# A change to a kernel

A Trainium2 kernel in raw Bass. Each change is traced through the code before it is run; then its result is given, and at the end why.

## The inputs

From the reference program:

~~~python
kernel_name = 'mk_decoder_postln_d2_seqx_r8_53abc7'
~~~

The reference program's inputs, by name, type and shape:

~~~text
x: float32 [32, 64, 256]
ctx_2048: float32 [32, 64, 256]
L0_attn_Wq: float32 [256, 256]
L0_attn_Wk: float32 [256, 256]
L0_attn_Wv: float32 [256, 256]
L0_attn_Wo: float32 [256, 256]
L0_attn_gamma: float32 [16]
L0_attn_beta: float32 [16]
L0_xattn_q_w: float32 [256, 256]
L0_xattn_q_b: float32 [256]
L0_xattn_k_w: float32 [256, 256]
L0_xattn_k_b: float32 [256]
L0_xattn_v_w: float32 [256, 256]
L0_xattn_v_b: float32 [256]
L0_xattn_k_img_w: float32 [256, 256]
L0_xattn_k_img_b: float32 [256]
L0_xattn_v_img_w: float32 [256, 256]
L0_xattn_v_img_b: float32 [256]
L0_xattn_o_w: float32 [256, 256]
L0_xattn_o_b: float32 [256]
L0_xattn_norm_q_w: float32 [256]
L0_xattn_norm_k_w: float32 [256]
L0_xattn_norm_k_img_w: float32 [256]
L0_ffn_Wg: float32 [16, 256]
L0_ffn_W1: float32 [16, 176, 256]
L0_ffn_W3: float32 [16, 176, 256]
L0_ffn_W2: float32 [16, 256, 176]
L0_ffn_Ws1: float32 [352, 256]
L0_ffn_Ws3: float32 [352, 256]
L0_ffn_Ws2: float32 [256, 352]
L1_attn_Wq: float32 [256, 256]
L1_attn_Wk: float32 [256, 64]
L1_attn_Wv: float32 [256, 64]
L1_attn_Wo: float32 [256, 256]
L1_xattn_Wq: float32 [256, 256]
L1_xattn_Wk: float32 [256, 256]
L1_xattn_Wv: float32 [256, 256]
L1_ffn_rw1: float32 [256, 128]
L1_ffn_rw2: float32 [128, 8]
L1_ffn_w1: float32 [8, 256, 1024]
L1_ffn_b1: float32 [8, 1024]
L1_ffn_w2: float32 [8, 1024, 256]
L1_ffn_b2: float32 [8, 256]
~~~

## The kernel

This version passes the check below. Parts that the changes do not touch are left out, as marked.

~~~python
import concourse.bass as bass
from concourse import mybir
from contextlib import ExitStack
import numpy as np
F32 = mybir.dt.float32
U32 = mybir.dt.uint32
ACT = mybir.ActivationFunctionType
ALU = mybir.AluOpType
AX = mybir.AxisListType.X
BATCH, SEQ, DIM = 32, 64, 256
TOKENS = BATCH * SEQ
P = 128
TILES = TOKENS // P
TG = 4
GROUPS = TILES // TG
GTOK = TG * P
KC = DIM // P
PER = P // SEQ
GSEQ = TG * PER
# ... lines 20 to 23 left out
H16, D16 = 16, 16
# ... lines 25 to 27 left out
class Event:
    def __init__(self, es, nc, name, per, primed=False, step=1, continues=None):
        self.per, self.step, self.primed = per, step, primed
        if continues is None:
            self.sem, self.base = es.enter_context(nc.semaphore(name)), 0
        else:
            assert not primed and not continues.primed and not continues.base
            self.sem, self.base = continues.sem, GROUPS * continues.per * continues.step
    def prime(self, engine):
        engine.sem_inc(self.sem, self.per * self.step)
    def at(self, g, k):
        return g * (self.per * self.step) + (k + 1 + (self.per if self.primed else 0)) * self.step + self.base
class Chain:
    def __init__(self, es, nc, name, per):
        self.sem, self.per, self.k = es.enter_context(nc.semaphore(name)), per, 0
# ... lines 43 to 48 left out
class Steps:
    def __init__(self, sem, k=0):
        self.sem, self.k = sem, k
    def __call__(self, engine, instruction):
        self.k += 1
        instruction.then_inc(self.sem, 1)
        engine.wait_ge(self.sem, self.k)
    def link(self, engine, _, instruction):
        self(engine, instruction)
class Ring:
    def __init__(self, banks, full, emptied, uses):
        self.banks, self.full, self.emptied, self.uses = banks, full, emptied, uses
        self.at = {name: i for i, (name, _) in enumerate(uses)}
        self.next = 0
        assert len(uses) % 2 == 0 and len(self.at) == len(uses) == full.per
    def bank(self, name):
        return self.banks[self.at[name] % 2]
    def rank(self, i):
        return sum(e == self.uses[i][1] for _, e in self.uses[:i])
    def before_fill(self, pe, g, name):
        i = self.at[name]
        assert i == self.next, (name, i, self.next)
        self.next += 1
        e = self.emptied[self.uses[i - 2][1]]
        if i >= 2:
            pe.wait_ge(e.sem, e.at(g, self.rank(i - 2)))
        else:
            pe.wait_ge(e.sem, e.at(g, self.rank(len(self.uses) + i - 2) - e.per))
    def begin(self, name):
        self.next = self.at[name] if name else 0
    def skip(self, engine, count, g, first, end):
# ... lines 80 to 85 stand in the diff
    def wait_filled_before(self, engine, g, name):
        engine.wait_ge(self.full.sem, self.full.at(g, self.at[name] - self.full.per))
    def wait_emptied_before(self, engine, g, name):
        i = self.at[name]
        e = self.emptied[self.uses[i][1]]
        engine.wait_ge(e.sem, e.at(g, self.rank(i) - e.per))
    def wait_full(self, engine, g, name):
        engine.wait_ge(self.full.sem, self.full.at(g, self.at[name]))
    def wait_emptied(self, engine, g, name):
        i = self.at[name]
        e = self.emptied[self.uses[i][1]]
        engine.wait_ge(e.sem, e.at(g, self.rank(i)))
def settle(engine, passed):
    engine.sem_inc(passed, 1)
def heads(ap, h):
    return ap.rearrange("p (h d) -> p h d", h=h)
# ... lines 102 to 104 left out
    last = max(lag for _, lag in stages)
# ... lines 106 to 111 left out
        self.fillers = {}
# ... lines 113 to 129 left out
    def names(self):
        out = []
        for s in range(TG + self.lag + 2):
            out += self.fillers.get(s, [])
            out += [(self.x + n, s - self.lag - k) for n, k in (("otr", 1), ("out", 2)) if 0 <= s - self.lag - k < TG]
        return out
def core_pe(nc, pe, g, c, ring, still, masked, S, OB, weights, turned, values, O, OT, ident, out_product,
            fill=None):
    hc = c.h // KC
    for step in range(TG + c.lag + 2):
# ... lines 140 to 188 left out
        if 0 <= step - c.lag - 1 < TG:
# ... lines 190 to 195 left out
            last.then_inc(ring.full.sem, 1)
        if 0 <= step - c.lag - 2 < TG:
# ... lines 198 to 200 left out
            out_product(ring.bank((c.x + "out", t)), t).then_inc(ring.full.sem, 1)
# ... lines 202 to 217 left out
def core_turned_output(nc, act, g, c, t, ring, OT):
# ... lines 219 to 227 left out
    nc.scalar.activation(dst, src, ACT.Copy).then_inc(ring.emptied["A"].sem, 1)
# ... lines 229 to 238 left out
def masks_dve(nc, g, dst, src, hm, c):
    for b in range(c.nb):
        mask_bank(nc, False, dst, src, hm, c, b, range(DVE_MASKS)).then_inc(c.masked.sem, 1)
def masks_act(nc, act, g, ring, last_turned, dst, src, hm, c):
    ring.wait_emptied(act, g, last_turned)
    for b in range(c.nb):
        mask_bank(nc, True, dst, src, hm, c, b, range(DVE_MASKS, 8)).then_inc(c.masked_act.sem, 1)
class Norm:
    def __init__(self, es, nc, fx, x, continues=None):
        self.fx = fx
# ... lines 249 to 259 left out
    def root(self, nc, pool, g, t, mv, rs, neghalf, chain, of=0):
# ... lines 261 to 268 left out
def softmax_scores(nc, dve, g, c, t, S, W, mx, chain, cneg):
    for b in range(2):
        u = 2 * t + b
        dve.wait_ge(c.s_full.sem, c.s_full.at(g, u))
        src, dst = heads(S[u % 4][:], 8), W[:, t % 2, 8 * b:8 * b + 8, :]
        top = mx[:, t, 8 * b:8 * b + 8]
        if cneg is not None:
            chain.link(dve, g, nc.vector.tensor_tensor(dst, src, cneg[:].unsqueeze(1).broadcast_to([P, 8, SEQ]),
                                                       ALU.add))
            src = dst
# ... lines 279 to 285 stand in the diff
                act.wait_ge(c.s_used.sem, c.s_used.at(g, 2 * step + b))
                part = W[:, step % 2, 8 * b:8 * b + 8, :]
                nc.scalar.activation(part, part, ACT.Exp, scale=scale).then_inc(c.p_ready.sem, 1)
        for name in c.fillers.get(step, []):
            empty(*name)
        if 0 <= step - 1 < TG:
            for b in range(2):
                u = 2 * (step - 1) + b
                act.wait_ge(c.pt_full.sem, c.pt_full.at(g, u))
                nc.scalar.activation(WT[:, (step - 1) % 2, 4 * b:4 * b + 4, :],
                                     S[u % 4][:].rearrange("p (j q) -> p j q", j=4),
# ... lines 297 to 302 stand in the diff
                         ACT.Copy).then_inc(ring.emptied["A"].sem, 1)
def turn(nc, pe, g, ring, name, sources, ident):
    for m, src in enumerate(sources):
        last = nc.tensor.transpose(ring.bank(name)[:, m * P:(m + 1) * P], src, ident[:])
    last.then_inc(ring.full.sem, 1)
# ... lines 308 to 310 left out
        last = nc.tensor.matmul(dst, stills[i], movings[i], start=i == 0, stop=i == n - 1)
# ... lines 312 to 314 left out
def layer0(nc, es, io, fx):
    PJ, SB, OB = fx.PJ, fx.SB, fx.OB
    la = Core(es, nc, "la_", H16, D16, True, True)
    xa = Core(es, nc, "xa_", H16, D16, False, True)
# ... lines 319 to 335 stand in the diff
    emptied = {k: ev("emptied" + k, sum(e == k for _, e in uses), True) for k in "AD"}
    ring = Ring(PJ, full, emptied, uses)
    fold = es.enter_context(nc.semaphore("l0_fold"))
    folded = es.enter_context(nc.semaphore("l0_folded"))
# ... lines 340 to 342 left out
    ld_x, ld_xt, ld_c = ev("ld_x", 1, step=16), ev("ld_xt", 1, step=16), ev("ld_c", 1, step=16)
    sq = ev("sq", TG)
    ss = ev("ss", 1)
    root = ev("root", 1)
    qn = ev("qn", TG)
    ssk, ssq = ev("ssk", TG), ev("ssq", TG)
# ... lines 349 to 352 left out
    fx.norms = (ln1, ln2)
    dve_chain = Chain(es, nc, "l0_dve_chain", 33)
    pool_chain = Chain(es, nc, "l0_pool_chain", 4 * TG)
    WLOADS, NLOADS = 4 * 16, 13 * 16
    with ExitStack() as mem:
        def sb(name, shape):
            return mem.enter_context(nc.sbuf_tensor("l0_" + name, shape, F32))
        wqk, wv = sb("wqk", [P, KC, 2 * DIM]), sb("wv", [P, KC, DIM])
        wo, wg = sb("wo", [P, KC, DIM]), sb("wg", [P, KC, E0])
        xwq, xwk, xwv, xwo = (sb("xw" + n, [P, KC, DIM]) for n in "qkvo")
        centre, gcentre = sb("centre", [P, P]), sb("gcentre", [P, P])
        gb, betab, cb = sb("gb", [P, 2]), sb("betab", [P, P]), sb("cb", [P, P])
        qb, kb, vb, ob = sb("qb", [P, DIM]), sb("kb", [P, DIM]), sb("vb", [P, P]), sb("ob", [P, DIM])
        nq, nk = sb("nq", [P, DIM]), sb("nk", [P, DIM])
        XIN, XTIN, CT = sb("XIN", [P, TG, DIM]), sb("XTIN", [P, KC, GTOK]), sb("CT", [P, KC, GTOK])
        X, XT = sb("X", [P, TG, DIM]), sb("XT", [P, KC, GTOK])
        QB, QN = sb("QB", [P, TG, 2 * DIM]), sb("QN", [P, TG, 2 * DIM])
        wnat = QN[:].rearrange("p (n m) o -> p n m o", n=2)[:, :, :, 0:DIM]
        QB2 = sb("QB2", [P, TG, 2 * DIM])
# ... lines 372 to 378 stand in the diff
        s1, s2 = sb("s1", [P, 2 * TG]), sb("s2", [P, 2 * TG])
        st, mv, rs = sb("st", [P, TG, 6]), sb("mv", [P, TG, 2]), sb("rs", [P, TG])
        den, mx = sb("den", [P, TG, H16]), sb("mx", [P, TG, H16])
# ... lines 382 to 388 left out
        with nc.Block() as block:
            @block.sync
            def _(sp):
# ... lines 392 to 400 left out
                def load(g, again):
                    if again:
                        ring.wait_filled_before(sp, g - 1, ("la_v", TG - 1))
                    sp.dma_start(XTIN[:], io["xT"][:, bass.ds(g * GTOK, GTOK)].rearrange(
                        "(m p) t -> p m t", p=P)).then_inc(ld_xt.sem, 16)
                    if again:
                        ring.wait_filled_before(sp, g, ("xa_v", TG - 1))
                    sp.dma_start(CT[:], io["cT"][:, bass.ds(g * GTOK, GTOK)].rearrange(
                        "(m p) t -> p m t", p=P)).then_inc(ld_c.sem, 16)
                    if again:
                        ring.wait_emptied_before(sp, g, ("la_out", TG - 1))
# ... lines 412 to 422 left out
            def _(pool):
                nc.gpsimd.memset(V[:], 0.0)
                nc.gpsimd.memset(V2[:], 0.0).then_inc(zeroed, 1)
                pool.wait_ge(zeroed, 1)
                for a in range(2):
                    half = slice(a * SEQ, (a + 1) * SEQ)
# ... lines 429 to 432 left out
                def roots(g, t, sums, src, dst, done, chain, at):
                    pool.wait_ge(sums.sem, sums.at(g, t))
                    settle(pool, fx.pool_passed)
                    chain.link(pool, at, nc.gpsimd.tensor_scalar(dst, src, 1.0 / DIM, EPS_RMS, ALU.mult, ALU.add))
                    nc.gpsimd.tensor_tensor(dst, dst, fx.neghalf[:, 0:1], ALU.pow).then_inc(done.sem, 1)
# ... lines 438 to 440 left out
                def group(g):
                    for t in range(TG):
                        ln1.root(nc, pool, g, t, mv, rs, fx.neghalf, pool_chain)
                    for t in range(TG):
                        roots(g, t, ssq, s1[:, TG + t:TG + t + 1], s2[:, TG + t:TG + t + 1], qr, pool_chain, g)
                    for t in range(TG):
                        ln2.root(nc, pool, g, t, mv, rs, fx.neghalf, pool_chain)
# ... lines 448 to 453 left out
                group(GROUPS - 1)
            @block.scalar
            def _(act):
# ... lines 457 to 485 stand in the diff
                                act.wait_ge(la.s_used.sem, la.s_used.at(g, step * la.nb + b))
                                part = W[:, step % 2, 8 * b:8 * b + 8, :]
                                nc.scalar.activation(part, part, ACT.Square, scale=0.25).then_inc(la.p_ready.sem, 1)
                        for name, t in la.fillers.get(step, []):
                            if name == "xa_trk":
                                turned(nc, act, g, ring, (name, t), QKT2[:, KC:2 * KC, t * P:(t + 1) * P], KC)
                        if 0 <= step - la.lag - 1 < TG:
                            core_turned_output(nc, act, g, la, step - la.lag - 1, ring, OT)
                    for n, t in xq_steps:
                        if n == "xa_xtr":
                            turned(nc, act, g, ring, (n, t), XT[:, :, t * P:(t + 1) * P], KC)
                        elif n == "xa_q":
                            ring.wait_emptied(act, g, (n, t))
                            nc.scalar.activation(SQ[:, t, 0:DIM], QB2[:, t, 0:DIM], ACT.Square,
                                                 accum_out=s1[:, TG + t:TG + t + 1]).then_inc(ssq.sem, 1)
# ... lines 501 to 507 stand in the diff
                            turned(nc, act, g, ring, (n, t), XT[:, :, t * P:(t + 1) * P], KC)
                    act.wait_ge(ln2.done.sem, ln2.done.at(g, TG - 1))
# ... lines 510 to 524 stand in the diff
            def _(dve):
                dve.wait_ge(fx.ready, fx.READY)
                dve.wait_ge(ld_w, WLOADS)
                nc.vector.tensor_scalar(gcentre[:], centre[:], gb[:, 0:1], None, ALU.mult)
                nc.vector.tensor_scalar(betab[:], fx.ones[:], gb[:, 1:2], None, ALU.mult).then_inc(folded, 1)
                dve.wait_ge(fold, 1)
                nc.vector.tensor_copy(cb[:], OB[0][:, 0:P])
                for n in range(2):
                    for m in range(KC):
                        last = nc.vector.tensor_copy(
                            wqk[:, m, n * DIM:(n + 1) * DIM], SB[2 * n + m][:, 0:DIM])
                last.then_inc(folded, 1)
# ... lines 537 to 566 stand in the diff
                                                ALU.add).then_inc(emptied["D"].sem, 1)
                        ring.wait_emptied(dve, g, (name, t))
# ... lines 569 to 576 stand in the diff
                                u = step * la.nb + b
                                dve.wait_ge(la.s_full.sem, la.s_full.at(g, u))
                                nc.vector.tensor_tensor(W[:, step % 2, 8 * b:8 * b + 8, :], heads(SB[u % 4][:], 8),
                                                        fx.cmask[:].unsqueeze(1).broadcast_to([P, 8, SEQ]),
                                                        ALU.mult).then_inc(la.s_used.sem, 1)
                        for name, t in la.fillers.get(step, []):
                            bank = ring.bank((name, t))
                            if name == "xa_v":
                                ring.wait_full(dve, g, (name, t))
                                for a in range(2):
                                    half = slice(a * SEQ, (a + 1) * SEQ)
# ... lines 588 to 591 left out
                                last.then_inc(emptied["D"].sem, 1)
# ... lines 593 to 608 left out
                    for n, t in xq_steps:
                        if n == "xa_q":
                            ring.wait_full(dve, g, (n, t))
                            nc.vector.tensor_tensor(QB2[:, t, 0:DIM], ring.bank((n, t))[:, 0:DIM], qb[:],
                                                    ALU.add).then_inc(emptied["D"].sem, 1)
                            if t == 0:
                                ring.wait_emptied(dve, g, ("xa_trk", TG - 1))
                            some_masks(KM, QKT2[:, KC:2 * KC], xa, t, range(DVE_MASKS), False)
                        elif n == "xa_trq":
                            dve.wait_ge(qr.sem, qr.at(g, t))
                            nc.vector.scalar_tensor_tensor(out=QB2[:, t, 0:DIM], in0=QB2[:, t, 0:DIM],
                                                           scalar=s2[:, TG + t:TG + t + 1], in1=nq[:],
                                                           op0=ALU.mult, op1=ALU.mult).then_inc(qn2.sem, 1)
# ... lines 622 to 627 stand in the diff
                            t = step - xa.lag - 2
# ... lines 629 to 651 stand in the diff
                pe.wait_ge(fx.ready, fx.READY)
                pe.wait_ge(ld_w, WLOADS)
                pe.wait_ge(folded, 1)
                nc.tensor.matmul(OB[0][:, 0:P], betab[:], centre[:], start=True, stop=True)
# ... lines 656 to 661 left out
                last.then_inc(fold, 1)
                pe.wait_ge(folded, 2)
                pe.wait_ge(ld_n, NLOADS)
                def project(g, name, t, x, w):
# ... lines 666 to 686 stand in the diff
                            pe.wait_ge(kn2.sem, kn2.at(g, t))
                            return turn(nc, pe, g, ring, (name, t),
                                        [QB2[:, t, DIM + m * P:DIM + (m + 1) * P] for m in range(KC)], fx.ident)
                        bank = ring.bank((name, t))
                        for s in range(PER):
                            tok = slice(t * P + s * SEQ, t * P + (s + 1) * SEQ)
                            for a in range(2):
                                last = product(nc, bank[a * SEQ:(a + 1) * SEQ, s * P:(s + 1) * P],
                                               [CT[:, m, tok] for m in range(KC)],
                                               [xwv[:, m, a * P:(a + 1) * P] for m in range(KC)])
                        last.then_inc(full.sem, 1)
                    def out_la(bank, t):
                        return product(nc, bank[:, 0:DIM], chunks(OT, t), [wo[:, m, :] for m in range(KC)])
                    core_pe(nc, pe, g, la, ring, QKT[:, KC:2 * KC], QM, SB, OB, W, None, V, O, OT, fx.ident, out_la,
                            context)
                    for n, t in xq_steps:
                        if n == "xa_q":
                            ring.before_fill(pe, g, (n, t))
                            ring.wait_emptied(pe, g, ("xa_xtr", t))
                            dst = ring.bank((n, t))[:, 0:DIM]
                            product(nc, dst, chunks(XT, t), [xwq[:, m, :] for m in range(KC)]).then_inc(full.sem, 1)
                        else:
                            ring.before_fill(pe, g, (n, t))
                            if n == "xa_xtr":
                                pe.wait_ge(ln1.done.sem, ln1.done.at(g, t))
                                src = X
                            else:
                                pe.wait_ge(qn2.sem, qn2.at(g, t))
# ... lines 715 to 723 stand in the diff
                        if n == "r_xtr":
                            pe.wait_ge(ln2.done.sem, ln2.done.at(g, t))
                            turn(nc, pe, g, ring, (n, t), [X[:, t, m * P:(m + 1) * P] for m in range(KC)], fx.ident)
                        else:
# ... lines 728 to 744 stand in the diff
    def __init__(self, es, nc, mem, kept, x, e, k, groups, slot_tiles, first_tile,
                 row_shift):
        self.e, self.k, self.groups, self.slot_tiles, self.first_tile = e, k, groups, slot_tiles, first_tile
        self.row_shift = row_shift
        sb = lambda n, shape, dt=F32: mem.enter_context(nc.sbuf_tensor(x + n, shape, dt))
# ... lines 750 to 767 left out
        sem = lambda n: es.enter_context(nc.semaphore(x + n))
# ... lines 769 to 771 left out
        self.steps = Steps(sem("steps"))
# ... lines 773 to 869 left out
def tile_pipeline(engine, step, n, split=0, at_split=None):
# ... lines 871 to 882 left out
def moe0(nc, es, io, fx):
# ... lines 884 to 886 left out
    with ExitStack() as mem:
        def sb(name, shape, dt=F32):
            return mem.enter_context(nc.sbuf_tensor("m0_" + name, shape, dt))
        def sem(name):
            return es.enter_context(nc.semaphore("m0_" + name))
# ... lines 892 to 908 left out
        with nc.Block() as block:
            @block.sync
            def _(sp):
# ... lines 912 to 938 left out
            def _(pool):
# ... lines 940 to 948 left out
            def _(act):
                r.on_act(nc, act)
                def rows(j, b):
                    act.wait_ge(t_full, j + 5)
                    nc.scalar.activation(XGT[:, b % 2, :], BT[b % 2][:, 0:KC * P], ACT.Copy).then_inc(t_used, 1)
# ... lines 954 to 975 left out
            def _(dve):
# ... lines 977 to 994 left out
            def _(pe):
# ... lines 996 to 1043 left out
def layer1(nc, es, io, fx):
    PJ, SB, OB = fx.PJ, fx.SB, fx.OB
# ... lines 1046 to 1048 left out
    xq_steps = staggered(("xb_xtr", 0), ("xb_q", 1))
    engine_of = {"xb_out": "D", "sa_out": "D", "r1_logit": "D"}
    sa.fillers = {i: [(n, t), (n, t + 1)] for i, (n, t) in enumerate((n, t) for n in ("xb_k", "xb_v") for t in (0, 2))}
# ... lines 1052 to 1056 left out
    uses = [(n, engine_of.get(n[0], "A")) for n in names]
    def ev(name, per, primed=False, step=1):
        return Event(es, nc, "l1_" + name, per, primed, step)
    full = ev("full", len(uses), True)
    emptied = {k: ev("emptied" + k, sum(e == k for _, e in uses), True) for k in "AD"}
    ring = Ring(PJ, full, emptied, uses)
    zeroed = es.enter_context(nc.semaphore("l1_zeroed"))
    ld_n = es.enter_context(nc.semaphore("l1_ld_n"))
    ld_c = ev("ld_c", 1, step=16)
# ... lines 1066 to 1070 left out
    kn, qn = ev("kn", TG), ev("qn", TG)
    kept_x = ev("kept_x", 1, True, 16)
    ln0, (ln1, ln2) = Norm(es, nc, fx, "l1n0_"), (Norm(es, nc, fx, None, n) for n in fx.norms)
    dve_chain = Chain(es, nc, "l1_dve_chain", 6 + 3 * TG + 2 + 2 * 2 * TG + 2 * TG - 1)
# ... lines 1075 to 1077 left out
    with ExitStack() as mem:
        def sb(name, shape, dt=F32):
            return mem.enter_context(nc.sbuf_tensor("l1_" + name, shape, dt))
        wq, wk, wv, wo = sb("wq", [P, KC, DIM]), sb("wk", [P, KC, DIM]), sb("wv", [P, KC, SEQ]), sb("wo", [P, KC, DIM])
        xwq, xwkv = sb("xwq", [P, KC, DIM]), sb("xwkv", [P, KC, 2 * DIM])
        rw1, rw2 = sb("rw1", [P, KC, P]), sb("rw2", [P, E1])
        XIN, SH, GA = sb("XIN", [P, TG, DIM]), sb("SH", [P, SHARED, TG, DIM]), sb("GA", [P, TG, TOP0, DIM])
        slots, weight = sb("slots", [P, TG, TOP0], U32), sb("weight", [P, TG, TOP0])
        CT, X, XT = sb("CT", [P, KC, GTOK]), sb("X", [P, TG, DIM]), sb("XT", [P, KC, GTOK])
        QKT, KN, QN = sb("QKT", [P, 2 * KC, GTOK]), sb("KN", [P, TG, DIM]), sb("QN", [P, TG, DIM])
        KT, QT = sb("KT", [P, KC, GTOK]), sb("QT", [P, KC, GTOK])
        SQK = QN
        QM = sb("QM", [P, KC, GSEQ, 16, SEQ])
        KM = QM[:].rearrange("p m s h q -> p (m s h q)")[:, 0:KC * GSEQ * 8 * SEQ].rearrange(
            "p (m s h q) -> p m s h q", m=KC, s=GSEQ, h=8)
        W, WT = sb("W", [P, 2, H32, SEQ]), sb("WT", [P, 2, H16 // 2, P])
        VS, VX = sb("VS", [P, TG, PER, 8, 2 * 17]), sb("VX", [P, TG, H32, 2 * 9])
        O, OT, HR = sb("O", [P, 2, DIM]), sb("OT", [P, KC, GTOK]), sb("HR", [P, GTOK])
        SS, R = sb("SS", [P, 2, TG, H32]), sb("R", [P, 2, TG, H32])
# ... lines 1097 to 1100 left out
        SQ = WT[:].rearrange("p a j q -> p (a j q)")[:, 0:TG * DIM].rearrange("p (t o) -> p t o", t=TG)
        WS = W[:, :, 0:H16, :]
        with nc.Block() as block:
            @block.sync
            def _(sp):
# ... lines 1106 to 1118 left out
            def _(pool):
# ... lines 1120 to 1122 left out
                for a in range(2):
                    half = slice(a * SEQ, (a + 1) * SEQ)
# ... lines 1125 to 1159 left out
            def _(act):
# ... lines 1161 to 1163 left out
                with act.Fori(0, GROUPS) as g:
# ... lines 1165 to 1168 left out
                        nc.scalar.activation(squares[:, t, :], src, ACT.Square).then_inc(emptied["A"].sem, 1)
                    def empty(name, t):
# ... lines 1171 to 1173 left out
                        for s in range(PER):
                            half = slice(s * SEQ, (s + 1) * SEQ)
                            last = nc.scalar.activation(VX[half, t, :, s * 9:s * 9 + 8],
                                                        heads(ring.bank((name, t))[half, 0:DIM], H32), ACT.Copy)
                        last.then_inc(emptied["A"].sem, 1)
# ... lines 1179 to 1184 left out
                                                 ACT.Copy).then_inc(emptied["A"].sem, 1)
                    masks_act(nc, act, g, ring, ("sa_k", KC - 1), KM, QKT[:, KC:2 * KC], fx.hm16, sa)
                    for t in range(TG):
                        name = ("sa_v", t)
                        ring.wait_full(act, g, name)
                        for a in range(2):
                            half = slice(a * SEQ, (a + 1) * SEQ)
# ... lines 1192 to 1195 left out
                        last.then_inc(emptied["A"].sem, 1)
# ... lines 1197 to 1203 left out
                    nc.scalar.activation(R[:], SS[:], ACT.Sqrt, bias=fx.epsrms[:, 0:1],
                                         scale=1.0 / D32).then_inc(root.sem, 1)
# ... lines 1206 to 1255 left out
                        nc.vector.tensor_tensor(x, y, x, ALU.add).then_inc(emptied["D"].sem, 1)
# ... lines 1257 to 1304 left out
                                            1.0, None, ALU.mult).then_inc(emptied["D"].sem, 1)
# ... lines 1306 to 1375 left out
def moe1(nc, es, io, fx):
# ... lines 1377 to 1379 left out
    with ExitStack() as kept:
        def keep(name, shape):
            return kept.enter_context(nc.sbuf_tensor("m1_" + name, shape, F32))
        def sem(name):
            return es.enter_context(nc.semaphore("m1_" + name))
        AC, ZB = keep("AC", [P, TILES, E2]), keep("ZB", [P, DIM])
        z_done = sem("z_done")
        with ExitStack() as mem:
            def sb(name, shape):
                return mem.enter_context(nc.sbuf_tensor("m1_" + name, shape, F32))
# ... lines 1390 to 1587 left out
        PAIRS, AHEAD = TILES // 2, 4
# ... lines 1589 to 1597 left out
        with ExitStack() as mem:
            def sb(name, shape):
                return mem.enter_context(nc.sbuf_tensor("fin_" + name, shape, F32))
            X, GA = sb("X", [P, TILES, DIM]), sb("GA", [P, TILES, TOP1, DIM])
# ... lines 1602 to 1679 left out
def decoder(nc, io, stages=3):
    es = ExitStack()
    with es:
        fx = Fixed()
        def sb(name, shape):
            return es.enter_context(nc.sbuf_tensor(name, shape, F32))
        banks = [es.enter_context(nc.psum_tensor(f"bank{i}", [P, 512], F32)) for i in range(8)]
        fx.PJ, fx.SB, fx.OB = banks[0:2], banks[2:6], banks[6:8]
        fx.ident, fx.ones = sb("ident", [P, P]), sb("ones", [P, P])
        fx.cmask = sb("cmask", [P, SEQ])
        fx.cneg = sb("cneg", [P, SEQ])
        fx.hm16 = sb("hm16", [P, 8])
        fx.hm8 = sb("hm8", [P, 16])
        fx.neghalf, fx.epsln, fx.epsrms = sb("neghalf", [P, 1]), sb("epsln", [P, 1]), sb("epsrms", [P, 1])
        fx.NS0 = -(-((TOKENS * TOP0 + E0 * (P - 1)) // P) // 4) * 4
        fx.NS1 = -(-((TOKENS * TOP1 + E1 * (P - 1)) // P) // 4) * 4
        rows = SHARED * TOKENS + fx.NS0 * P
        fx.xs, fx.ys = (nc.dram_tensor(n, (rows, DIM), F32).ap() for n in ("xs", "ys"))
        fx.xs1, fx.ys1 = (nc.dram_tensor(n, (rows, DIM), F32).ap() for n, rows in
                          (("xs1", TOKENS + fx.NS1 * P), ("ys1", fx.NS1 * P)))
        fx.tri = sb("tri", [P, NGRP, NGRP])
        fx.last_first = sb("last_first", [P, E0])
        fx.before = sb("before", [P, P])
        fx.thresholds = sb("thresholds", [P, TILES])
        fx.tile_row = sb("tile_row", [P, fx.NS0])
        fx.zeros = sb("zeros", [P, DIM])
        fx.slots_zeroed = es.enter_context(nc.semaphore("slots_zeroed"))
        fx.slots_zeroed1 = es.enter_context(nc.semaphore("slots_zeroed1"))
        fx.LG, fx.LG1 = sb("LG", [P, TILES, E0]), sb("LG1", [P, TILES, E1])
        (fx.pos0, fx.wt0), (fx.pos1, fx.wt1) = (
            (es.enter_context(nc.sbuf_tensor(n + "pos", [P, TILES, k], U32)), sb(n + "wt", [P, TILES, k]))
            for n, k in (("r0_", TOP0), ("r1_", TOP1)))
        fx.ready = es.enter_context(nc.semaphore("constants"))
        fx.READY = 15 * 16
        fx.dve_passed, fx.pool_passed = (es.enter_context(nc.semaphore(n)) for n in ("dve_passed", "pool_passed"))
# ... lines 1715 to 1779 left out
    both = [np.concatenate([a["L0_ffn_" + n], a["L0_ffn_" + m].reshape(SHARED, I0, DIM)]) for n, m in
            (("W1", "Ws1"), ("W3", "Ws3"))]
# ... lines 1782 to 1805 left out
~~~

## The check

Each version is built for the chip and then run in the instruction-level simulator with its race detector on. The run must end, and the outputs must be finite and agree with the reference within bounds. A version can fail by a data race, a semaphore race, a deadlock, NaN or inf, wrong values, a read of memory that it has not written, or a refusal by the build. The simulator fills memory that was never written with NaN and refuses most reads of bytes that still belong to an earlier tile.

## Change 1, to the kernel above

~~~diff
--- before.py
+++ after.py
@@ -80,6 +80,8 @@
         a, b = self.at[first] if first else 0, self.at[end] if end else len(self.uses)
         before, n = (sum(count is self.full or self.emptied[e] is count for _, e in part)
                      for part in (self.uses[:a], self.uses[a:b]))
+        if n == 0:
+            return
         if a:
             engine.wait_ge(count.sem, count.at(g, before - 1))
         engine.sem_inc(count.sem, n)
@@ -279,7 +281,7 @@
         chain.link(dve, g, nc.vector.tensor_reduce(top, src, AX, ALU.max))
         nc.vector.tensor_tensor(dst, src, top.unsqueeze(2).broadcast_to([P, 8, SEQ]),
                                 ALU.subtract).then_inc(c.s_used.sem, 1)
-def softmax_act(nc, act, g, c, ring, S, W, WT, OT, scale, empty=None):
+def softmax_act(nc, act, g, c, ring, S, W, WT, OT, scale, empty=None, each=None):
     for step in range(TG + c.lag + 1):
         if step < TG:
             for b in range(2):
@@ -297,6 +299,8 @@
                                      ACT.Copy).then_inc(c.pt_used.sem, 1)
         if 0 <= step - c.lag - 1 < TG:
             core_turned_output(nc, act, g, c, step - c.lag - 1, ring, OT)
+        if each is not None:
+            each(step)
 def turned(nc, act, g, ring, name, dst, n):
     ring.wait_full(act, g, name)
     nc.scalar.activation(dst, ring.bank(name)[:, 0:n * P].rearrange("p (m q) -> p m q", m=n),
@@ -319,17 +323,15 @@
     xq_steps = staggered(("xa_xtr", 0), ("xa_q", 1), ("xa_trq", 3))
     fx.linear_core, fx.softmax_core = la, xa
     rt_steps = staggered(("r_xtr", 0), ("r_logit", 1))
-    eng = {"xa_xtr": "A", "xa_q": "D", "xa_trq": "A", "r_xtr": "A", "r_logit": "D"}
     la.values_ahead = 1
     la.fillers = {step: [(n, t), (n, t + 1)] for step, n, t in (
         (0, "xa_v", 0), (1, "xa_v", 2), (2, "xa_trk", 0), (3, "xa_trk", 2))}
-    uses = [(("la_tr", t), "A") for t in range(TG)]
-    core_eng = {"xa_k": "D", "xa_v": "D", "xa_trk": "A", "la_otr": "A", "la_out": "D", "xa_otr": "A", "xa_out": "D"}
-    uses += [(n, core_eng[n[0]]) for n in la.names()] + [((n, t), eng[n]) for n, t in xq_steps]
-    uses += [(n, core_eng[n[0]]) for n in xa.names()]
-    ahead = [((n, t), e) for n, e in (("la_qk", "D"), ("la_v", "A"), ("xa_k", "D")) for t in range(TG)]
-    uses += ahead + [((n, t), eng[n]) for n, t in rt_steps]
-    ahead = [n for n, _ in ahead]
+    order = [(n, t) for n in ("la_qk", "la_v", "xa_k") for t in range(TG)]
+    xa.fillers = {0: order[0:2], 1: order[2:4], 2: order[4:8], 3: order[8:12]}
+    AHEAD, AFTER, TURN, ROUTER = order[0], ("xa_otr", 0), ("la_tr", 0), ("r_xtr", 0)
+    names = la.names() + xq_steps + xa.names() + [("la_tr", t) for t in range(TG)] + rt_steps
+    by_dve = ("la_qk", "xa_k", "xa_v", "la_out", "xa_q", "xa_out", "r_logit")
+    uses = [(n, "D" if n[0] in by_dve else "A") for n in names]
     def ev(name, per, primed=False, step=1):
         return Event(es, nc, "l0_" + name, per, primed, step)
     full = ev("full", len(uses), True)
@@ -372,7 +374,7 @@
         QKT, QKT2 = sb("QKT", [P, 2 * KC, GTOK]), sb("QKT2", [P, 2 * KC, GTOK])
         QM, KM = sb("QM", [P, KC, GSEQ, 8, SEQ]), sb("KM", [P, KC, GSEQ, 8, SEQ])
         W, WT = sb("W", [P, 2, H16, SEQ]), sb("WT", [P, 2, H16 // 2, P])
-        SQ = WT[:].rearrange("p a j q -> p (a j q)").rearrange("p (t o) -> p t o", t=TG)
+        SQ = sb("SQ", [P, TG, 2 * DIM])
         V, V2 = sb("V", [P, TG, H16, 2 * 17]), sb("V2", [P, TG, PER, 8, 2 * 17])
         O, OT = sb("O", [P, 2, DIM]), sb("OT", [P, KC, GTOK])
         SS, RS = sb("SS", [P, TG, 32]), sb("RS", [P, TG, 32])
@@ -457,29 +459,31 @@
                 kept_x.prime(act)
                 act.wait_ge(fx.ready, fx.READY)
                 act.wait_ge(zeroed, 2)
-                def inputs(g):
-                    for t in range(TG):
-                        ring.wait_emptied(act, g - 1, ("la_qk", t))
+                def inputs(g, name, t):
+                    if name == "la_qk":
+                        ring.wait_emptied(act, g - 1, (name, t))
                         nc.scalar.activation(SQ[:, t, :], QB[:, t, :], ACT.Square).then_inc(sq.sem, 1)
-                    for t in range(TG):
-                        name = ("la_v", t)
-                        ring.wait_full(act, g - 1, name)
+                    elif name == "la_v":
+                        ring.wait_full(act, g - 1, (name, t))
                         for s in range(PER):
                             half = slice(s * SEQ, (s + 1) * SEQ)
                             last = nc.scalar.activation(V[half, t, :, s * 17:s * 17 + 16],
-                                                        heads(ring.bank(name)[half, 0:DIM], H16), ACT.Copy)
+                                                        heads(ring.bank((name, t))[half, 0:DIM], H16), ACT.Copy)
                         last.then_inc(emptied["A"].sem, 1)
-                    act.wait_ge(ss.sem, ss.at(g, 0))
+                    else:
+                        if t == 0:
+                            act.wait_ge(ss.sem, ss.at(g, 0))
+                        ring.wait_emptied(act, g - 1, (name, t))
+                        nc.scalar.activation(SQ[:, t, 0:DIM], QB2[:, t, DIM:2 * DIM], ACT.Square,
+                                             accum_out=s1[:, t:t + 1]).then_inc(ssk.sem, 1)
+                def roots(g):
                     nc.scalar.activation(RS[:], SS[:], ACT.Sqrt, bias=fx.epsln[:, 0:1],
                                          scale=1.0 / D16).then_inc(root.sem, 1)
-                    for t in range(TG):
-                        ring.wait_emptied(act, g - 1, ("xa_k", t))
-                        nc.scalar.activation(SQ[:, t, 0:DIM], QB2[:, t, DIM:2 * DIM], ACT.Square,
-                                             accum_out=s1[:, t:t + 1]).then_inc(ssk.sem, 1)
-                def group(g):
-                    for t in range(TG):
-                        turned(nc, act, g, ring, ("la_tr", t), QKT[:, :, t * P:(t + 1) * P], 2 * KC)
-                    masks_act(nc, act, g, ring, ("la_tr", TG - 1), QM, QKT, fx.hm16, la)
+                def turned_inputs(g):
+                    for t in range(TG):
+                        turned(nc, act, g - 1, ring, ("la_tr", t), QKT[:, :, t * P:(t + 1) * P], 2 * KC)
+                    masks_act(nc, act, g - 1, ring, ("la_tr", TG - 1), QM, QKT, fx.hm16, la)
+                def group(g, more):
                     for step in range(TG + la.lag + 2):
                         if step < TG:
                             for b in range(la.nb):
@@ -501,7 +505,17 @@
                             some_masks(KM, QKT2[:, KC:2 * KC], xa, t, range(DVE_MASKS, 8), True)
                         else:
                             turned(nc, act, g, ring, (n, t), QKT2[:, 0:KC, t * P:(t + 1) * P], KC)
-                    softmax_act(nc, act, g, xa, ring, SB, W, WT, OT, 0.25)
+                    def ahead(name, t):
+                        if more:
+                            inputs(g + 1, name, t)
+                        elif (name, t) == AHEAD:
+                            ring.skip(act, emptied["A"], g, AHEAD, AFTER)
+                    softmax_act(nc, act, g, xa, ring, SB, W, WT, OT, 0.25, ahead,
+                                lambda step: roots(g + 1) if more and step == TG else None)
+                    if more:
+                        turned_inputs(g + 1)
+                    else:
+                        ring.skip(act, emptied["A"], g, TURN, ROUTER)
                 def router(g):
                     for n, t in rt_steps:
                         if n == "r_xtr":
@@ -510,15 +524,17 @@
                     for n in range(SHARED):
                         act.dma_start(fx.xs[bass.ds(g * GTOK + n * TOKENS, GTOK), :].rearrange(
                             "(t p) d -> p t d", p=P), X[:]).then_inc(kept_x.sem, 16)
-                ring.skip(act, emptied["A"], -1, None, ahead[0])
-                inputs(0)
-                ring.skip(act, emptied["A"], -1, ("r_xtr", 0), None)
+                ring.skip(act, emptied["A"], -1, None, AHEAD)
+                for name in order:
+                    inputs(0, *name)
+                roots(0)
+                ring.skip(act, emptied["A"], -1, AFTER, TURN)
+                turned_inputs(0)
+                ring.skip(act, emptied["A"], -1, ROUTER, None)
                 with act.Fori(0, GROUPS - 1) as g:
-                    group(g)
-                    inputs(g + 1)
+                    group(g, True)
                     router(g)
-                group(GROUPS - 1)
-                ring.skip(act, emptied["A"], GROUPS - 1, ahead[0], ("r_xtr", 0))
+                group(GROUPS - 1, False)
                 router(GROUPS - 1)
                 act.wait_ge(kept_x.sem, 16 * SHARED * (GROUPS + 1))
             @block.vector
@@ -537,30 +553,34 @@
                 dve.wait_ge(folded, 2)
                 dve.wait_ge(ld_n, NLOADS)
                 dve.wait_ge(zeroed, 2)
-                def inputs(g, chain, at):
-                    for t in range(TG):
-                        name = ("la_qk", t)
-                        ring.wait_full(dve, g - 1, name)
+                def inputs(g, name, t):
+                    bank = ring.bank((name, t))
+                    if name == "la_qk":
+                        ring.wait_full(dve, g - 1, (name, t))
                         nc.vector.tensor_tensor(QB[:, t, :].rearrange("p (n o) -> p n o", o=P),
-                                                ring.bank(name)[:].rearrange("p (n o) -> p n o", o=P),
+                                                bank[:].rearrange("p (n o) -> p n o", o=P),
                                                 cb[:].unsqueeze(1).broadcast_to([P, 4, P]),
                                                 ALU.add).then_inc(emptied["D"].sem, 1)
-                    for t in range(TG):
-                        dve.wait_ge(sq.sem, sq.at(g, t))
-                        last = nc.vector.tensor_reduce(SS[:, t, :], heads(SQ[:, t, :], 32), AX, ALU.add)
-                    last.then_inc(ss.sem, 1)
-                    for t in range(TG):
-                        name = ("xa_k", t)
-                        ring.wait_full(dve, g - 1, name)
-                        nc.vector.tensor_tensor(QB2[:, t, DIM:2 * DIM], ring.bank(name)[:, 0:DIM], kb[:],
+                    elif name == "xa_k":
+                        if t == 0:
+                            for u in range(TG):
+                                dve.wait_ge(sq.sem, sq.at(g, u))
+                                last = nc.vector.tensor_reduce(SS[:, u, :], heads(SQ[:, u, :], 32), AX, ALU.add)
+                            last.then_inc(ss.sem, 1)
+                        ring.wait_full(dve, g - 1, (name, t))
+                        nc.vector.tensor_tensor(QB2[:, t, DIM:2 * DIM], bank[:, 0:DIM], kb[:],
                                                 ALU.add).then_inc(emptied["D"].sem, 1)
+                def normalise(g, chain, at):
                     dve.wait_ge(root.sem, root.at(g, 0))
                     chain.link(dve, at, nc.vector.reciprocal(RS[:], RS[:]))
                     for t in range(TG):
                         nc.vector.tensor_tensor(heads(QN[:, t, :], 32), heads(QB[:, t, :], 32),
                                                 RS[:, t, :].unsqueeze(2).broadcast_to([P, 32, 16]),
                                                 ALU.mult).then_inc(qn.sem, 1)
-                def group(g):
+                def mask_inputs(g):
+                    ring.wait_emptied(dve, g - 1, ("la_tr", TG - 1))
+                    masks_dve(nc, g, QM, QKT, fx.hm16, la)
+                def group(g, more):
                     def residual(name, t, old, norm):
                         ring.wait_full(dve, g, (name, t))
                         nc.vector.tensor_tensor(X[:, t, :], ring.bank((name, t))[:, 0:DIM], old,
@@ -569,8 +589,6 @@
                         if norm is ln2:
                             dve_chain.link(dve, g, nc.vector.tensor_tensor(X[:, t, :], X[:, t, :], ob[:], ALU.add))
                         norm.moments(nc, dve, g, t, X[:, t, :], st, mv, dve_chain)
-                    ring.wait_emptied(dve, g, ("la_tr", TG - 1))
-                    masks_dve(nc, g, QM, QKT, fx.hm16, la)
                     for step in range(TG + la.lag + 3):
                         if step < TG:
                             for b in range(la.nb):
@@ -622,6 +640,11 @@
                     for step in range(TG + xa.lag + 3):
                         if step < TG:
                             softmax_scores(nc, dve, g, xa, step, SB, W, mx, dve_chain, None)
+                        for name, t in xa.fillers.get(step, []):
+                            if more:
+                                inputs(g + 1, name, t)
+                            elif (name, t) == AHEAD:
+                                ring.skip(dve, emptied["D"], g, AHEAD, AFTER)
                         if 0 <= step - xa.lag < TG:
                             core_outputs(nc, dve, g, xa, step - xa.lag, OB, O, den, dve_chain, None)
                         if 0 <= step - xa.lag - 2 < TG:
@@ -629,23 +652,29 @@
                             residual("xa_out", t, X[:, t, :], ln2)
                         if 0 <= step - xa.lag - 3 < TG:
                             ln2.apply(nc, dve, g, step - xa.lag - 3, X[:, step - xa.lag - 3, :], mv, rs)
+                        if more and step == TG + 1:
+                            normalise(g + 1, dve_chain, g)
+                    if more:
+                        mask_inputs(g + 1)
                 def router(g):
                     for t in range(TG):
                         name = ("r_logit", t)
                         ring.wait_full(dve, g, name)
                         nc.vector.tensor_scalar(fx.LG[:, bass.ds(g * TG + t, 1), :], ring.bank(name)[:, 0:E0].unsqueeze(1),
                                                 1.0, None, ALU.mult).then_inc(emptied["D"].sem, 1)
-                ring.skip(dve, emptied["D"], -1, None, ahead[0])
-                inputs(0, Steps(folded, 2), 0)
-                ring.skip(dve, emptied["D"], -1, ("r_xtr", 0), None)
+                ring.skip(dve, emptied["D"], -1, None, AHEAD)
+                for name in order:
+                    inputs(0, *name)
+                normalise(0, Steps(folded, 2), 0)
+                ring.skip(dve, emptied["D"], -1, AFTER, TURN)
+                mask_inputs(0)
+                ring.skip(dve, emptied["D"], -1, ROUTER, None)
                 with dve.Fori(0, GROUPS - 1) as g:
-                    group(g)
-                    inputs(g + 1, dve_chain, g)
+                    group(g, True)
                     router(g)
                 dve_chain.close()
                 dve_chain.k = 0
-                group(GROUPS - 1)
-                ring.skip(dve, emptied["D"], GROUPS - 1, ahead[0], ("r_xtr", 0))
+                group(GROUPS - 1, False)
                 router(GROUPS - 1)
             @block.tensor
             def _(pe):
@@ -666,21 +695,21 @@
                     ring.before_fill(pe, g, (name, t))
                     dst = ring.bank((name, t))[:, 0:w.shape[2]]
                     product(nc, dst, chunks(x, t), [w[:, m, :] for m in range(KC)]).then_inc(full.sem, 1)
-                def inputs(g):
-                    pe.wait_ge(ld_xt.sem, ld_xt.at(g, 0))
-                    for t in range(TG):
-                        project(g - 1, "la_qk", t, XTIN, wqk)
-                    for t in range(TG):
-                        project(g - 1, "la_v", t, XTIN, wv)
-                    pe.wait_ge(ld_c.sem, ld_c.at(g, 0))
-                    for t in range(TG):
-                        project(g - 1, "xa_k", t, CT, xwk)
-                def group(g):
+                def inputs(g, name, t):
+                    if (name, t) == ("la_qk", 0):
+                        pe.wait_ge(ld_xt.sem, ld_xt.at(g, 0))
+                    if (name, t) == ("xa_k", 0):
+                        pe.wait_ge(ld_c.sem, ld_c.at(g, 0))
+                    x, w = {"la_qk": (XTIN, wqk), "la_v": (XTIN, wv), "xa_k": (CT, xwk)}[name]
+                    project(g - 1, name, t, x, w)
+                def turn_inputs(g):
+                    for t in range(TG):
+                        ring.before_fill(pe, g - 1, ("la_tr", t))
+                        pe.wait_ge(qn.sem, qn.at(g, t))
+                        turn(nc, pe, g - 1, ring, ("la_tr", t), [QN[:, t, i * P:(i + 1) * P] for i in range(4)],
+                             fx.ident)
+                def group(g, more):
                     ring.begin(None)
-                    for t in range(TG):
-                        ring.before_fill(pe, g, ("la_tr", t))
-                        pe.wait_ge(qn.sem, qn.at(g, t))
-                        turn(nc, pe, g, ring, ("la_tr", t), [QN[:, t, i * P:(i + 1) * P] for i in range(4)], fx.ident)
                     def context(name, t):
                         ring.before_fill(pe, g, (name, t))
                         if name == "xa_trk":
@@ -715,9 +744,22 @@
                                 src = QB2
                             turn(nc, pe, g, ring, (n, t), [src[:, t, m * P:(m + 1) * P] for m in range(KC)], fx.ident)
                     ring.wait_emptied(pe, g, ("xa_trq", TG - 1))
+                    def ahead(name, t):
+                        if more:
+                            inputs(g + 1, name, t)
+                        elif (name, t) == AHEAD:
+                            ring.skip(pe, full, g, AHEAD, AFTER)
+                            ring.begin(AFTER)
                     def out_xa(bank, t):
                         return product(nc, bank[:, 0:DIM], chunks(OT, t), [xwo[:, m, :] for m in range(KC)])
-                    core_pe(nc, pe, g, xa, ring, QKT2[:, 0:KC], KM, SB, OB, W, WT, V2, O, OT, fx.ident, out_xa)
+                    core_pe(nc, pe, g, xa, ring, QKT2[:, 0:KC], KM, SB, OB, W, WT, V2, O, OT, fx.ident, out_xa,
+                            ahead)
+                    if more:
+                        turn_inputs(g + 1)
+                    else:
+                        ring.skip(pe, full, g, TURN, ROUTER)
+                        ring.begin(ROUTER)
+                        ring.wait_emptied(pe, g, ("xa_out", TG - 1))
                 def router(g):
                     for n, t in rt_steps:
                         ring.before_fill(pe, g, (n, t))
@@ -728,17 +770,18 @@
                             ring.wait_emptied(pe, g, ("r_xtr", t))
                             product(nc, ring.bank((n, t))[:, 0:E0], chunks(XT, t),
                                     [wg[:, m, :] for m in range(KC)]).then_inc(full.sem, 1)
-                ring.skip(pe, full, -1, None, ahead[0])
-                ring.begin(ahead[0])
-                inputs(0)
-                ring.skip(pe, full, -1, ("r_xtr", 0), None)
+                ring.skip(pe, full, -1, None, AHEAD)
+                ring.begin(AHEAD)
+                for name in order:
+                    inputs(0, *name)
+                ring.skip(pe, full, -1, AFTER, TURN)
+                ring.begin(TURN)
+                turn_inputs(0)
+                ring.skip(pe, full, -1, ROUTER, None)
                 with pe.Fori(0, GROUPS - 1) as g:
-                    group(g)
-                    inputs(g + 1)
+                    group(g, True)
                     router(g)
-                group(GROUPS - 1)
-                ring.skip(pe, full, GROUPS - 1, ahead[0], ("r_xtr", 0))
-                ring.begin(("r_xtr", 0))
+                group(GROUPS - 1, False)
                 router(GROUPS - 1)
 I32 = mybir.dt.int32
 class Route:
~~~

### Trace

1. Hunks in order.
- `Ring.skip`: returns when `n == 0`.
- `softmax_act`: gains `each`, called at the end of every step.
- Ring list: `la_tr` moves from the front to behind `xa.names()`, and `xa.fillers` carries la_qk, la_v and xa_k.
- `SQ`: its own [128, 4, 512] buffer, no longer an alias of `WT`.
- ACT: `inputs` is cut per use; `roots` and `turned_inputs` are split out; the last group skips.
- DVE: `inputs`, `normalise` and `mask_inputs` are split, and the next group's work moves into the xa loop.
- PE: `inputs` per use, `turn_inputs`, `ahead`, and new skips and begins.

2. Ring length. la.names has 8 fillers + 8 = 16, xq_steps 12, xa.names 12 + 8 = 20, la_tr 4, rt_steps 8. The total is 60, as before: even, and the names are distinct. The A uses are xa_trk, la_otr, xa_xtr, xa_trq, la_v, xa_otr, la_tr, r_xtr (32). The D uses are la_qk, xa_k, xa_v, la_out, xa_q, xa_out, r_logit (28). Each keeps the engine it had.

3. Is the span from `AHEAD` to `AFTER` exactly the 12 inputs? `names()` lists a step's fillers first, then otr for `s - lag - 1`. With lag 2, xa_otr 0 falls at s=3, behind `order[8:12]`, so the span is 12 uses (4 A, 8 D). With lag 1 the prologue's PE `inputs` would meet `assert i == self.next`. The lag's setting is left out. The code has pt copies at step-1 and separate output work at step-lag, which fits a lag of at least 2. Nothing printed contradicts that.

4. Prologue counts. A primed event's `at(-1, k)` is k+1. PE adds 28 to `full` for the uses before `AHEAD`, fills 12 (count 40), skips xa_otr/xa_out (48), turns four (52), skips eight (60 = per). Each nonzero-start skip first waits for its own predecessor. For la_tr 0, before_fill waits on xa_out 2, supplied by DVE's `ring.skip(dve, emptied["D"], -1, AFTER, TURN)`, which comes after `normalise(0)`. DVE's skip does not depend on la_tr, so this closes. In cycle 0 the first two fills wait on the last two router uses of cycle -1, which the ROUTER skips supply.

5. Middle group, fillers at steps 0 and 1. Could the four queues cross? DVE does `softmax_scores` and then QB from la_qk; ACT does Exp and then the square, waiting for `emptied["D"]`. PE's la_qk 0 needs xa_trq 2 emptied, and PE has already waited for xa_trq 3. No cycle.

6. Step 2 places four la_v fills over two banks: la_v 2 needs la_v 0 emptied by ACT, which first does Exp(2), which needs DVE scores(2), which needs PE scores(2). This is sound if PE issues its scores before its fill, and would be circular otherwise. The body of `core_pe` there is left out; both consumers printed take scores first and fillers second. The question stays with an unseen line, so no failure follows from the printed code. At step 3, xa_k 0 on DVE waits for all four `sq`, which ACT produced at steps 0 and 1, then raises `ss`, which ACT's xa_k 0 waits for. DVE empties xa_k without waiting for ACT's xa_k. No cycle.

7. `roots(g + 1)` runs on ACT at step 4, after `ss` was waited at step 3. DVE's `normalise` at step 5 waits for `root`. ACT's step 4 needs xa_otr 1, whose O comes from DVE step 3. Thus DVE step 5 waits only for earlier DVE work. `turn_inputs` then finds `qn`, and la_tr 0 needs xa_out 2, which DVE empties at step 6. `mask_inputs` is after the loop and waits for ACT's la_tr 3. This closes too.

8. SQ. Could ACT overwrite it under DVE's reduce? The xa_k square waits `ss` at t=0, the reduce's increment. The next la_qk square comes later on ACT. The junk squares from xa_q also follow. As WT is now being written by `softmax_act` in the same interval, the old alias would have been a conflict; the separate buffer removes it. `SQ` bytes read by the reduce are `SQ[:, u, :]`, written by the la_qk squares behind `sq`.

9. QB, RS, SS, QN. QB for g+1 is written after DVE waited `sq` of group g, so ACT's read has finished, and after DVE's own normalise. RS is overwritten by ACT after la_tr of group g, which depended on `qn`. SS is rewritten after DVE waited `root`. QN is rewritten at step 5, after `mask_inputs` of the previous turn waited for la_tr 3, so PE's reads are over.

10. QB2's upper half: PE's xa_trk transposes read it, and DVE waited `("xa_trk", TG - 1)` emptied at xa_q 0. V: PE's la values precede la_otr, which ACT consumed. QKT and QM for g+1 are written after the whole xa core, long after la scores. s1[:, t] is reread by Pool before kn2 and xa_trk, which ACT also consumed. All ordered.

11. Loads. XTIN(g+1) waits on la_v of cycle g-1, CT(g+1) on xa_v of cycle g, XIN(g+1) on la_out of cycle g. PE needs XTIN and CT in the xa part of group g, after xa_v. la_out is no obstacle, since XIN comes later.

12. Last group. At step 0 ACT adds 4, DVE 8 and PE 12, then `ring.begin(AFTER)`. xa_otr 0 waits xa_k 2's D count, which comes from the skip rather than from a real evacuation. Could the bank still be read by ACT? Its real last users are xa_trq/xa_q uses. PE waited xa_trq 3, and A increments are in list order, so all xa_trq are out; xa_q 3's evacuation precedes xa_trq 3. At the router the la_tr counts are skipped in the same way, and `ring.wait_emptied(pe, g, ("xa_out", TG - 1))` covers the banks.

13. dve_chain: the loop body keeps one reciprocal link, so 33 holds; the last group omits a middle link, and k simply runs on consecutively.

14. Space. The new buffer is 4·512·4 = 8192 bytes. Printed layer 0 buffers, with SQ: weights and biases 24072 plus wg, XIN to XT 20480, QB/QN/QB2 24576, QKT pair 16384, QM and KM 65536, W/WT/SQ 24576, V pair 17408, O/OT 6144, small ones about 1.7 KB: near 200.9 KB. Printed persistent constants of known size add 1024 + 512 + 96 + 12 + 512 + 64 + 1024 = 3244; tri, LG, tile_row and the routing arrays depend on constants left out, and are small. The Trainium skill's SBUF page gives about 208 KiB (212,992 bytes) usable, leaving several KB for them.

15. Forecast: no printed line gives a race, a cycle or a stale read. The riskiest access is PE's reuse of ring banks behind skipped counts, closed by the waits on xa_trq 3 and xa_out 3. The residual doubt is core_pe's fill position, xa's lag and the space margin. A pass is expected.

Verdict before the run: it passes the check (chance of passing: 77 in 100).

### Result

The version passed the check.

## Why change 1 passed

A near version failed with a data race:

~~~text
PsumBankConflict: PSUM bank conflict (core 0): PE WRITE(bank0) and the earlier DVE READ(bank0) both use PSUM bank 0, partitions 0-31, and nothing orders them: the earlier instruction is DVE instruction #557 and engine PE is only synchronized with DVE instructions through #556.
Prior Instruction I-1596 : DVE TensorTensor wait:S[l0_full]>=287 out=[dt.float32@l0_X_set+512:[[1024, 128], [1, 256]]] in=[dt.float32@bank0_set:[[512, 128], [1, 256]], dt.float32@l0_X_set+512:[[1024, 128], [1, 256]]] op=AluOpType.add  update:S[l0_emptiedD]++1
[cut]
~~~

From that version to this one:

~~~diff
--- before.py
+++ after.py
@@ -760,4 +760,5 @@
                         ring.skip(pe, full, g, TURN, ROUTER)
                         ring.begin(ROUTER)
+                        ring.wait_emptied(pe, g, ("xa_out", TG - 1))
                 def router(g):
                     for n, t in rt_steps:
~~~

The weak point is the last group, where `la_tr` is not filled. `before_fill` for r_xtr 0 (index 52, bank 0) waits only for index 50, la_tr 2, an "A" use whose count ACT supplies through `ring.skip(act, emptied["A"], g, TURN, ROUTER)`. Nothing in that wait covers DVE. The bank's last real use is xa_out 2 (index 46, bank 0), which DVE evacuates.

PE therefore needs `ring.wait_emptied(pe, g, ("xa_out", TG - 1))`. DVE raises the D count for xa_out 2 before xa_out 3, so this one wait covers both banks.

The near version lacks only that line. Its message fits: 3·60 + 46 + 1 + 60 = 287 is `full` for xa_out 2 in group 3, and `l0_X_set+512` is token tile 2. The PE write is cut from the message, but it is likely the r_xtr 0 transpose. Its other wait, `ln2.done` for tile 0, follows DVE's residual for tile 1 but not tile 2.

In middle groups la_tr 0 and la_tr 1 wait for xa_out 2 and 3 themselves. In the kernel before the change, the skipped uses ended with `xa_k`, a "D" use, so r_xtr 0 waited on DVE. The deciding rule comes from the message and the PSUM skill page: two engines on one bank and quadrant must be ordered.

The trace in hindsight. Step 12 decided it: it named the wait on xa_out 3 in the skipped last group as the line that covers the banks, though without deriving that the `before_fill` of r_xtr 0 waits only on ACT's count and that its wait on `ln2.done` stops short of tile 2. The counts recompute: 60 uses, 32 A and 28 D; 28, 40, 48, 52 and 60 on `full`; 200,920 and 3,244 bytes. Steps 3, 6 and 14 leaned on left-out lines: the lag, the fill position in `core_pe`, and the unlisted buffers. The pass settles those doubts for the build and the simulator; a run on a chip is not run.

To carry over. When a ring use is skipped by adding to its counts, check for each later fill which engine supplies the count it waits on, and whether that still orders the fill after the bank's last real reader. Here no use changed its engine, but the last skipped uses ahead of the router changed from xa_k (D) to la_tr (A), and that removed the order with DVE.
